# A change to a kernel

A Trainium2 kernel in raw Bass. Each change is traced through the code before it is run; then its result is given, and at the end why.

## The inputs

From the reference program:

~~~python
kernel_name = 'mk_seq_postln_d1_jaxref_r8_d1e1ea'
~~~

The reference program's inputs, by name, type and shape:

~~~text
L0_attn_x: float32 [2, 1024, 256]
L0_attn_wq_w: float32 [256, 256]
L0_attn_wq_b: float32 [256]
L0_attn_wk_w: float32 [64, 256]
L0_attn_wk_b: float32 [64]
L0_attn_wv_w: float32 [64, 256]
L0_attn_wv_b: float32 [64]
L0_attn_cp_w: float32 [256, 256]
L0_attn_cp_b: float32 [256]
L0_ffn_gate_w: float32 [16, 256]
L0_ffn_gate_b: float32 [16]
L0_ffn_w1_shared: float32 [256, 176]
L0_ffn_w2_shared: float32 [176, 256]
L0_ffn_w3_shared: float32 [256, 176]
L0_ffn_w1_routed: float32 [16, 256, 176]
L0_ffn_w2_routed: float32 [16, 176, 256]
L0_ffn_w3_routed: float32 [16, 256, 176]
~~~

## The kernel

This version passes the check below. Parts that the changes do not touch are left out, as marked.

~~~python
from contextlib import ExitStack
import concourse.bass as bass
import numpy as np
from concourse import mybir
F32 = mybir.dt.float32
F32R = mybir.dt.float32r
BF16 = mybir.dt.bfloat16
U16 = mybir.dt.uint16
U32 = mybir.dt.uint32
ALU = mybir.AluOpType
ACT = mybir.ActivationFunctionType
AX_X = mybir.AxisListType.X
P = 128
B, T, C = 2, 1024, 256
NH, G = 16, 4
NKV = NH // G
HD = C // NH
KVW = NKV * HD
KC = C // P
TT = T // P
HALF = 512
NHALF = T // HALF
TH = HALF // P
NE, HID, TOPK = 16, 176, 4
# ... lines 25 to 28 left out
EPS = 1e-5
NEG = -1e30
I32 = mybir.dt.int32
GROUPS = B * T // HALF
# ... lines 33 to 39 left out
assert NHALF * NKV == TT
NREST = 4
WLOADQ, WLOADK, WLOADS1, WLOADS2 = 2, 5, 3, 4
WARM = 9
NT = B * TT
# ... lines 45 to 53 stand in the diff
EARLY = 4
NFULL = ((GROUPS - 1) * HALF * TOPK - NE * (P - 1)) // P // 4 * 4
NPAIR = NRP + NSHP
# ... lines 57 to 69 stand in the diff
NK = len(HEADGROUPS)
def max_units(q):
# ... lines 72 to 111 left out
    after = {("wA", 0, 3): [("evac", 0)]}
# ... lines 113 to 118 left out
    after[("wU", 2)] = [("pv", NK // B - 1, len(exp_steps(1)) - 1)]
    after[("wU", 5)] = [("qload", s) for s in range(NK // 2)]
    after[("wU", 7)] = [("pv", 11, len(exp_steps(HEADGROUPS[11][1])) - 1)]
    after[("wU", 9)] = [("pv", 13, len(exp_steps(HEADGROUPS[13][1])) - 1)]
# ... lines 123 to 139 left out
    for u, _ in weight_units():
# ... lines 141 to 156 left out
STEPS_LATE = rows_steps()
LATE = [item for step in STEPS_LATE for item in step]
# ... lines 159 to 162 left out
def count(*kinds):
    return {item: n + 1 for n, item in enumerate(i for i in SEQ + LATE if i[0] in kinds)}
S_NO, T_NO = count(*S_KINDS), count(*T_KINDS)
LAST_NORM = [i for i in SEQ if i[0] == "norm"][-1]
BEFORE_LATE = {"S": sum(i[0] in S_KINDS for i in SEQ), "T": sum(i[0] in T_KINDS for i in SEQ)}
PV_NO, EVAC_NO = count("pv"), count("evac")
PROJ_NO, CP_NO, LN_NO = count("proj"), count("cp"), count("ln")
# ... lines 170 to 176 stand in the diff
BASE, TOP = 16512, 229344
CONSTS, MASKS = 15, 10
ONES_PAIR = 1.0019378662109375
QAT = (1, 2, 0)
BOUNDED = "counted on the chip from 16 experts and 80 tiles"
WORDER = [i[1:] for i in SEQ if i[0] == "wsplit"]
AORDER = [u for u in WORDER if u[0] != "wB"]
BORDER = [u for u in WORDER if u[0] == "wB"]
def attention_moe(nc, x, wq_w, wq_b, wk_w, wk_b, wv_w, wv_b, cp_w, cp_b, gate_w, gate_b,
                  w1_shared, w2_shared, w3_shared, w1_routed, w2_routed, w3_routed,
                  rot_q, rot_k, expert_of, iota_e, out):
    xs_dram = nc.dram_tensor("xs_scratch", (NX * REG, ROW), F32, kind="Internal").ap()
    y4_dram = nc.dram_tensor("y4_scratch", (FAR, C), F32, kind="Internal").ap()
    ctx = ExitStack()
    with ctx:
        def sem(name):
            return ctx.enter_context(nc.semaphore(name))
        def pb(name, shape, dt=F32, stack=ctx):
# ... lines 195 to 201 stand in the diff
            assert place[0] <= TOP, name
            return t
        ident = sb("ident", [P, P])
        ident_b = sb("ident_b", [P, P], BF16)
        mask_b = sb("mask_b", [P, P], BF16)
# ... lines 207 to 218 stand in the diff
        iota_b = sb("iota_b", [P, NE])
        regb = sb("regb", [P, NE])
        m128 = sb("m128", [P, NE])
        one16 = sb("one16", [P, NE])
        base = sb("base", [P, NE])
# ... lines 224 to 226 left out
        top = sb("top", [P, TH, 8])
        idx = sb("idx", [P, TH, 8], U32)
# ... lines 229 to 234 left out
        slotu = sb("slotu", [P, GROUPS, TH, TOPK], U32)
# ... lines 236 to 240 left out
        E_b = sb("E_b", [P, NTILE])
# ... lines 242 to 247 left out
        st1 = sb("st1", [P, 6])
        mv1 = sb("mv1", [P, 3, 2])
        ve1 = sb("ve1", [P, 3, 1])
# ... lines 251 to 257 stand in the diff
        mv2 = sb("mv2", [P, NSHP, 2, 2])
        ve2 = sb("ve2", [P, NSHP, 2])
        rs2 = sb("rs2", [P, NSHP, 2])
# ... lines 261 to 276 stand in the diff
        at_wA = place[0]
        wA = sb("wA", [P, NX, 2, C], F32R)
        weights = place[0]
        wB = sb("wB", [P, NX, C], F32R)
        wU = sb("wU", [P, NX, 2, KC, 2 * HID], F32R)
        place[0] = at_wA
        wA_raw = sb("wA_raw", [P, NX, 2, C])
# ... lines 284 to 291 stand in the diff
        assert place[0] <= weights_end
        place[0] = weights
# ... lines 294 to 315 left out
        place[0] = wU_at + 9 * slot - 2 * G * HALF * 2 - KC * 3 * T * 2
# ... lines 317 to 324 left out
        cpT = sb("cpT", [P, KC, C])
        assert place[0] <= weights_end, (place[0], weights_end)
# ... lines 327 to 333 stand in the diff
        psX = pb("psX", [P, 2, KC, P], F32, moe)
        psH = pb("psH", [P, 2, HALF], F32, moe)
        psG = pb("psG", [P, 2, 2, P], F32, moe)
        psR2 = pb("psR2", [P, HALF], F32, moe)
# ... lines 338 to 347 left out
        s_const = sem("s_const")
# ... lines 349 to 353 left out
        s_Sfree = sem("s_Sfree")
# ... lines 355 to 369 left out
        s_rs1 = sem("s_rs1")
        s_x1 = sem("s_x1")
# ... lines 372 to 379 stand in the diff
        s_pool = sem("s_pool")
        s_w = {u: sem("s_wld_" + "_".join(map(str, u))) for u in WORDER + LASTU}
# ... lines 382 to 385 left out
        s_wlob = sem("s_wlob")
# ... lines 387 to 391 left out
        s_xs = [sem(f"s_xs{i}") for i in range(NXS)]
        s_xT = sem("s_xT")
        s_xh = sem("s_xh")
        s_xl = sem("s_xl")
        s_up = sem("s_up")
        s_h1 = sem("s_h1")
        s_z = sem("s_z")
        s_tanh = sem("s_tanh")
        s_g = sem("s_g")
# ... lines 401 to 407 left out
        s_ysc = [sem(f"s_ysc{i}") for i in range(NYS)]
        s_y4a = [sem(f"s_y4a_{i}") for i in range(NSHP)]
        s_y4b = [sem(f"s_y4b_{i}") for i in range(NSHP)]
        s_sum = sem("s_sum")
        s_added = sem("s_added")
        s_shift = sem("s_shift")
        s_st2 = sem("s_st2")
        s_var2 = sem("s_var2")
        s_rstd2 = sem("s_rstd2")
# ... lines 417 to 426 stand in the diff
            return m < EARLY or m >= EARLY + NRP
        def shared_pair(m):
            return m if m < EARLY else m - NRP
        def sum_bank(n, t):
# ... lines 431 to 441 stand in the diff
                return [a[:, u[1]:u[2], n, :] for a, n in ((wA, 0), (wA, 1), (wA_raw, 1))]
            return [a[:, u[1], n, :, :] for a, n in ((wU, 0), (wU, 1), (wU_raw, 1))]
        def loads_of(u):
            return {"wA": 2 if u[1] == 0 else 1, "wB": 4 if u[1] == 0 else 2, "wU": 2}[u[0]]
        @block.sync
        def _(sp):
            def xload(b, half):
                t0 = b * T + half * HALF
# ... lines 450 to 549 left out
            def pads(e0):
                if e0 == 0:
                    sp.wait_ge(s_bi, 1)
                _, rows = nc.values_load_multi_w_load_instructions(
# ... lines 554 to 562 left out
            for n in range(NRP):
# ... lines 564 to 567 left out
                if 2 * n == NFULL:
                    sp.wait_ge(s_Sfree, S_NO[("list", 1)])
                    sp.wait_ge(s_scat[GROUPS - 1], 16 * TH * TOPK)
                    sp.wait_ge(s_pad, 16 * NX)
                if n % 2 == 0:
# ... lines 573 to 587 stand in the diff
            for i in range(NYS):
                sp.wait_ge(s_ysc[i], 16 * len([n for n in range(MOST) if n // 2 % NYS == i]))
            y4_rows = y4_dram.rearrange("(i p k) c -> p i (k c)", p=P, k=TOPK)
            for n in range(NSHP):
                for i, s in ((2 * n, s_y4a[n]), (2 * n + 1, s_y4b[n])):
                    sp.dma_start(y4[:, i, :, :].rearrange("p k c -> p (k c)"), y4_rows[:, i, :]).then_inc(s, 16)
# ... lines 594 to 599 left out
        def _(pool):
            chain = [0]
            def link(ins):
                chain[0] += 1
                ins.then_inc(s_pool, 1)
                pool.wait_ge(s_pool, chain[0])
            for m in (ident, ident_b, mask_b, padrow):
                nc.gpsimd.memset(m[:, :], 0.0).then_inc(s_const, 1)
            for m in (tri_b, ones_b):
                nc.gpsimd.memset(m[:, :], 1.0).then_inc(s_const, 1)
            pool.wait_ge(s_const, 6)
            for m in (ident, ident_b):
                nc.gpsimd.affine_select(out=m[:, :], in_=m[:, :], compare_op=ALU.not_equal, fill=1.0, base=0,
                                        pattern=[[-1, P]], channel_multiplier=1).then_inc(s_const, 1)
            nc.gpsimd.affine_select(out=mask_b[:, :], in_=mask_b[:, :], compare_op=ALU.is_ge, fill=NEG, base=0,
                                    pattern=[[-1, P]], channel_multiplier=1).then_inc(s_const, 1)
# ... lines 616 to 627 stand in the diff
            nc.gpsimd.iota(j128[:, :], pattern=[[0, 1]], base=0, channel_multiplier=P,
                           allow_small_or_imprecise_dtypes=True).then_inc(s_const, 1)
            nc.gpsimd.memset(KS[1][:, :, :].bitcast(F32), ONES_PAIR).then_inc(s_ones[1], 1)
            nc.gpsimd.memset(V[1][:, :, :, HD:2 * HD], 1.0).then_inc(s_ones[1], 1)
            def scatter_rows(b, q, n):
# ... lines 633 to 661 stand in the diff
                if kind == "split":
                    _, b, m, half = item
                    n = PROJ_NO[("proj", b, m, half)] - 1
                    rows = KVW if m == 0 else P
                    part = (kp if m == 0 else qp[:, m - 1, :, :])[:, :, half * HALF:(half + 1) * HALF]
                    pool.wait_ge(s_part2, n + 1)
                    nc.gpsimd.tensor_tensor(part[:, 2, :], rest[0:rows, n % NREST, :], part[:, 1, :], ALU.subtract).then_inc(s_part3, 1)
                elif kind == "norm":
# ... lines 670 to 674 left out
                    row = x1[:, tile_of(b, i), :]
                    nc.gpsimd.tensor_tensor(row, row, cpb_b[:, :], ALU.add).then_inc(s_res, 1)
                elif item in SEL_NO:
                    _, k, n, _ = item
                    pool.wait_ge(s_Tfree, T_NO[item])
                    blk = prob[:, (PV_NO[("pv", k, n)] - 1) % NPROB, :, 0:P]
                    nc.gpsimd.affine_select(out=blk, in_=blk, compare_op=ALU.is_ge, fill=0.0, base=0,
                                            pattern=[[0, G], [1, P]], channel_multiplier=-1).then_inc(s_diag, 1)
# ... lines 683 to 723 left out
            for n in range(NRP):
                send(n)
                if NSCAT + n < TH * TOPK:
                    scatter_rows(B - 1, NHALF - 1, NSCAT + n)
            def token_rows(n, t):
                i = 2 * n + t
                pool.wait_ge((s_y4a, s_y4b)[t][n], 16)
                link(nc.gpsimd.tensor_tensor(y4[:, i, 0:2, :], y4[:, i, 0:2, :], y4[:, i, 2:4, :], ALU.add))
                link(nc.gpsimd.tensor_tensor(y4[:, i, 0, :], y4[:, i, 0, :], y4[:, i, 1, :], ALU.add))
# ... lines 733 to 747 stand in the diff
                act.dma_start(bq_n[:, m:m + 1], wq_b[m * P:(m + 1) * P].rearrange("(p a) -> p a", a=1)).then_inc(s_wk, 16)
# ... lines 749 to 752 left out
            def run(item):
# ... lines 754 to 756 left out
                if kind == "st":
                    _, k, n, h = item
                    c0 = exp_steps(HEADGROUPS[k][1])[n][1]
                    step = PV_NO[("pv", k, n)] - 1
# ... lines 761 to 806 left out
                elif kind == "split":
                    _, b, m, half = item
                    n = PROJ_NO[("proj", b, m, half)] - 1
                    rows = KVW if m == 0 else P
                    part = (kp if m == 0 else qp[:, m - 1, :, :])[:, :, half * HALF:(half + 1) * HALF]
                    act.wait_ge(s_Sfree, S_NO[("proj", b, m, half)])
                    nc.scalar.copy(part[:, 1, :], rest[0:rows, n % NREST, :]).then_inc(s_part2, 1)
                elif kind == "yT":
                    act.wait_ge(s_T, T_NO[item])
                    nc.scalar.copy(yT[:, item[2] % 2, :, :], ps[:, 0:C].rearrange("p (k t) -> p k t", k=KC)).then_inc(s_Tfree, 1)
                elif kind == "ln":
# ... lines 818 to 825 stand in the diff
                    if k:
                        act.wait_ge(s_mrow, 16 * k)
                    act.wait_ge(s_T, T_NO[item])
                    nc.scalar.copy(MT[:, :], ps[0:MROWS * G * TH, :].bitcast(BF16)[:, 0:P]).then_inc(s_Tfree, 1)
                elif kind == "x1T":
                    _, b, i = item
# ... lines 832 to 839 stand in the diff
                    elif h and i % TH == 0:
# ... lines 841 to 850 stand in the diff
                    nc.scalar.activation(lg[:, :, :], lg[:, :, :], ACT.Tanh, scale=0.5).then_inc(s_th, 1)
                elif kind == "wsplit":
                    u = item[1:]
                    act.wait_ge(s_w[u], 16 * loads_of(u))
                    if u[0] == "wB":
                        if u[1]:
                            act.wait_ge(s_wlob, BORDER.index(u))
                        nc.scalar.copy(wBt[KB2:P, 0:u[2] - u[1], :], wB_raw[KB2:P, u[1]:u[2], :])
                        nc.scalar.copy(wB[0:KB2, u[1]:u[2], :], wB_raw[0:KB2, u[1]:u[2], :]).then_inc(s_whi, 1)
                    else:
                        hi, lo, raw = weight_part(u)
                        nc.scalar.copy(hi, raw).then_inc(s_whi, 1)
# ... lines 863 to 889 stand in the diff
                    act.wait_ge(s_down, m - 1)
                nc.scalar.copy(gh[:, m % 2, :, :, :], psG[:, :, :, :]).then_inc(s_gh, 1)
            def scaled(m):
                if shared(m):
                    return
                n = m - EARLY
# ... lines 896 to 899 left out
                for t, done in enumerate((s_y0, s_y1)):
                    nc.scalar.activation(ys[:, n % NYS, t, :], psY[:, t, 0:C], ACT.Identity,
                                         scale=sel[:, n % NSEL, t, 0:1]).then_inc(done, 1)
            act.wait_ge(s_pv, len(PV_NO))
            for i in range(-2, NPAIR + 2):
# ... lines 905 to 916 left out
                if 0 <= i + 1 < NPAIR:
# ... lines 918 to 920 left out
                for u in LAST_AT.get(i, ()):
# ... lines 922 to 930 stand in the diff
        @block.vector
        def _(dve):
            chain = [0]
            def link(ins):
                chain[0] += 1
                ins.then_inc(s_dve, 1)
                dve.wait_ge(s_dve, chain[0])
            nc.vector.memset(KS[0][:, :, :].bitcast(F32), ONES_PAIR).then_inc(s_ones[0], 1)
# ... lines 939 to 955 stand in the diff
                if kind in S_KINDS:
                    dve.wait_ge(s_S, S_NO[item])
                    ps = psR if item in LATE else psS[:, (S_NO[item] - 1) % 4, :]
# ... lines 959 to 968 left out
                if kind == "proj":
                    _, b, m, half = item
                    n = PROJ_NO[item] - 1
                    rows = KVW if m == 0 else P
# ... lines 973 to 1001 left out
                elif kind == "norm":
# ... lines 1003 to 1006 left out
                    if k:
                        dve.wait_ge(s_Sfree, S_NO[("norm", k - 1)])
# ... lines 1009 to 1011 left out
                    nc.vector.tensor_tensor(y[q][:, :, g * KVW:(g + 1) * KVW].rearrange("p i (h d) -> p i h d", h=G),
                                            ps[:, :, :, 0:HD], rc4.to_broadcast([P, TH, G, HD]), ALU.mult).then_inc(s_Sfree, 1)
                elif kind == "cp":
                    _, b, i = item
                    n = CP_NO[item] - 1
# ... lines 1017 to 1026 stand in the diff
                    src = ps[:, C:C + TH * NE] if item in LATE else ps[:, 0:TH * NE]
                    nc.vector.tensor_copy(lg[:, :, :], src.rearrange("p (i e) -> p i e", i=TH)).then_inc(s_Sfree, 1)
# ... lines 1029 to 1037 stand in the diff
                    for i in range(TH):
                        last = nc.vector.max(out=top[:, i, :], in_=lg[:, i, :])
                    link(last)
# ... lines 1041 to 1054 stand in the diff
                    tile_rows(True)
                elif kind == "rank":
                    _, b, q = item
                    h = b * NHALF + q
                    link(nc.vector.tensor_tensor(slotf[:, :, :], ps[:, 0:TH * NE].rearrange("p (i e) -> p i e", i=TH),
                                                 base[:, :].unsqueeze(1).to_broadcast([P, TH, NE]), ALU.add))
                    nc.vector.tensor_tensor(base[:, :], ps[:, TH * NE:TH * NE + NE], base[:, :], ALU.add).then_inc(s_Sfree, 1)
# ... lines 1062 to 1094 left out
            def tile_rows(rest_of):
# ... lines 1096 to 1108 left out
                nc.vector.tensor_copy(rep[:, 1, :], er[:, 3:4].to_broadcast([P, P])).then_inc(s_rep, 1)
# ... lines 1110 to 1114 left out
                    link(nc.vector.tensor_tensor(du[:, :], nu[:, 1:NE + 1], nu[:, 0:NE], ALU.subtract))
            for item in SEQ:
# ... lines 1117 to 1126 stand in the diff
                if m:
                    dve.wait_ge(s_g, m)
                nc.vector.tensor_tensor(z[:, :, :], h1[:, :, :], psH[:, :, HID:2 * HID], ALU.mult).then_inc(s_z, 1)
            def gated(m):
                dve.wait_ge(s_tanh, m + 1)
                dve.wait_ge(s_z, m + 1)
                if m:
# ... lines 1134 to 1142 stand in the diff
                nc.vector.tensor_tensor(gl[:, m % 2, :, :, :], psG[:, :, :, :], gh[:, m % 2, :, :, :].bitcast(F32),
# ... lines 1144 to 1163 stand in the diff
                    return
                dve.wait_ge(s_down, m + 1)
                n = shared_pair(m)
                if n == 0 or n >= EARLY:
                    for h in range(GROUPS - 1 if n == 0 else GROUPS):
                        dve.wait_ge(s_scat[h], 16 * TH * TOPK)
                for t, s in enumerate((s_y0, s_y1)):
                    row = x1[:, 2 * n + t, :]
                    nc.vector.scalar_tensor_tensor(out=row, in0=psY[:, t, 0:C], scalar=0.5, in1=row,
                                                   op0=ALU.mult, op1=ALU.add).then_inc(s, 1)
            for i in range(-2, NPAIR + 2):
# ... lines 1175 to 1178 left out
                if i + 2 < NPAIR:
                    low_rows(i + 2)
                    if not shared(i + 2):
                        if 2 * (i + 2 - EARLY) in (0, NFULL):
                            dve.wait_ge(s_Sfree, S_NO[("list", int(i + 2 > EARLY))])
# ... lines 1184 to 1188 left out
                if 0 <= i < NPAIR:
                    low_gated(i)
                for item in late(i, 1):
# ... lines 1192 to 1228 stand in the diff
            pe.wait_ge(s_const, 6)
            for n in range(WARM):
                mm(psS[:, 0, :], ones_b[:, :], ones_b[:, :].unsqueeze(1).to_broadcast([P, HALF // P, P]), start=True, stop=True)
            pe.wait_ge(s_const, MASKS)
# ... lines 1233 to 1420 left out
            pe.wait_ge(s_Sfree, BEFORE_LATE["S"])
            pe.wait_ge(s_evac, NK)
            experts = {}
# ... lines 1424 to 1438 stand in the diff
            def up(m):
                if m == 0:
                    pe.wait_ge(s_wlo, 1 + max(AORDER.index(u) for u in (("wU", 0), ("wA", 0, 3))))
                    pe.wait_ge(s_wlob, 1)
                if m == EARLY:
                    pe.wait_ge(s_wlo, len(AORDER))
                    pe.wait_ge(s_wlob, len(BORDER))
# ... lines 1446 to 1449 left out
                if not shared(m) and (m - EARLY) % 2 == 0:
                    n = m - EARLY
                    _, e = nc.values_load_multi_w_load_instructions(
# ... lines 1453 to 1456 left out
                if m:
                    pe.wait_ge(s_z, m)
                for t in tiles_of(m):
# ... lines 1460 to 1466 stand in the diff
                pe.wait_ge(s_g, m + 1)
                if m:
# ... lines 1469 to 1518 left out
    half = HD // 2
# ... lines 1520 to 1550 left out
~~~

## The check

Each version is built for the chip and then run in the instruction-level simulator with its race detector on. The run must end, and the outputs must be finite and agree with the reference within bounds. A version can fail by a data race, a semaphore race, a deadlock, NaN or inf, wrong values, a read of memory that it has not written, or a refusal by the build. The simulator fills memory that was never written with NaN and refuses most reads of bytes that still belong to an earlier tile. The race detector takes semaphore waits and drains, with what follows from them, as order. Queue order serves between TensorE's matmuls and transposes, except in the row-tile case below; on another engine it does not order a compute instruction's write after an earlier compute instruction's read, whatever the distance. It also counts as data races, when nothing orders them, two engines on one PSUM bank and 32-partition quadrant, reads included; two matmuls from different row tiles of one tiling mode into one bank and quadrant; and two Pool instructions in which different Q7 cores both read or both write the same 16 partitions, the cores being counted from each operand's start partition. A wait on an engine's compute instruction covers its earlier compute instructions. Most reads of SBUF or PSUM bytes last written under another tensor's name are refused, padding included.

## Change 1, to the kernel above

~~~diff
--- before.py
+++ after.py
@@ -45,9 +45,8 @@
 NX = NE + 1
 KA, KB, KB2 = P, HID - P, 64
 REG = B * T + P
-META = 8
-HALFROW = C + 2 * META
-ROW = HALFROW
+META = 3 * TOPK
+ROW = C + META
 NTILE = 2 * -(-(B * T * TOPK // P + NE) // 2)
 NRP = NTILE // 2
 NSHP = NT // 2
@@ -57,13 +56,17 @@
 LASTR = EARLY + NRP - 1
 MOST = (B * T * TOPK - P) // P + NE
 assert MOST == NTILE - 1
-ADDER = (("pool", "pool"), ("pe", "pe"), ("pool", "dve"), ("pe", "pool"), ("dve", "pe"), ("pool", "pe"), ("dve", "pe"), ("dve", "pe"))
+ADDER = (("pool", "pool"), ("pe", "pe"), ("dve", "pool"), ("pe", "dve"), ("pe", "pool"), ("pe", "dve"), ("pe", "pool"), ("pe", "pe"))
 SUMS = [(n, t) for n in range(NSHP) for t in range(2) if ADDER[n][t] == "pe"]
 FIRST_LATE = [s for s in SUMS if s[0] >= 2][0]
 POOLED = [(n, t) for n in range(NSHP) for t in range(2) if ADDER[n][t] == "pool"]
-POWS_AFTER = {(2, 0): (0, 1), (3, 1): (2, 3), (5, 0): (4,)}
+UNITS = [((n, 0), (n, 1)) for n in range(NSHP - 1)] + [((NSHP - 1, t),) for t in range(2)]
+POWS_AFTER = {(0, 1): (0,), (2, 1): (1, 2), (4, 1): (3, 4)}
+DVE_ORDER = [("sum", 2, 0), ("stat", 0), ("stat", 1), ("shift", 0), ("sum", 3, 1), ("shift", 1), ("stat", 2), ("stat", 3), ("shift", 2),
+             ("sum", 5, 1), ("stat", 4), ("shift", 3), ("shift", 4), ("stat", 5), ("stat", 6), ("shift", 5), ("stat", 7), ("shift", 6),
+             ("stat", 8), ("shift", 7), ("shift", 8)]
 FAR = B * T * TOPK
-NXS, NYS, NSEL = 4, 2, 6
+NXS, NYS, NSEL = 3, 2, 6
 NSCAT = 8
 PAD0 = 5
 HEADGROUPS = [(b, q, g) for b in range(B) for q in range(NHALF) for g in range(NKV)]
@@ -170,7 +173,6 @@
 SEL_NO = {item: n + 1 for n, item in enumerate(
     i for i in SEQ if i[0] == "st" and i[3] == G - 1 and exp_steps(HEADGROUPS[i[1]][1])[i[2]][2])}
 LASTCP = ("cp", B - 1, TT - 1)
-XT_NO = {m: n + 1 for n, m in enumerate(m for m in range(NPAIR) if m < EARLY or m >= EARLY + NRP)}
 UNDER = 5
 LAST_AT = {-2: LASTU[0:1], -1: LASTU[1:3], 0: LASTU[3:UNDER], 1: LASTU[UNDER:]}
 LOWS_AFTER = {1: LASTU[0:1], 2: LASTU[1:2], 3: LASTU[2:]}
@@ -195,7 +197,7 @@
             return stack.enter_context(nc.psum_tensor(name, shape, dt))
         place = [BASE]
         def sb(name, shape, dt=F32):
-            width = 2 if dt in (BF16, U16) else 4
+            width = 2 if dt is BF16 else 4
             size = -(-int(np.prod(shape[1:])) * width // 32) * 32
             t = nc.alloc_sbuf_tensor_at(name, shape, dt, offset=place[0])
             place[0] += size
@@ -207,12 +209,8 @@
         tri_b = sb("tri_b", [P, P], BF16)
         ones_b = sb("ones_b", [P, P], BF16)
         eps_pow = sb("eps_pow", [P, TH])
-        x1 = sb("x1", [P, NT, C])
-        x1p = sb("x1p", [P, TH, 2, HALFROW], U16)
+        x1row = sb("x1row", [P, NT, ROW])
         padrow = sb("padrow", [P, ROW])
-        idf = sb("idf", [P, TH, TOPK])
-        wts = sb("wts", [P, TH, TOPK])
-        dtab = sb("dtab", [P, NT, TOPK])
         cpb_b = sb("cpb_b", [P, C])
         gwT = sb("gwT", [P, KC, NE])
         gb_b = sb("gb_b", [P, NE])
@@ -251,7 +249,6 @@
         rs1 = sb("rs1", [P, 3, 1])
         sh1 = sb("sh1", [P, 3, 1])
         prs = sb("prs", [P, 2, 2, TOPK])
-        xm = sb("xm", [P, NXS, 2, 2, META])
         sel = sb("sel", [P, NSEL, 2, 2])
         dst = sb("dst", [P, NSEL, 2], U32)
         st2 = sb("st2", [P, 2, 6])
@@ -261,16 +258,15 @@
         sh2 = sb("sh2", [P, NSHP, 2])
         work = place[0]
         xh = sb("xh", [P, 2, 2, KC, P], F32R)
-        at_xl = place[0]
-        xl = sb("xl", [P, NXS, 2, KC, P], F32R)
+        xl = sb("xl", [P, 2, 2, KC, P], F32R)
         h1 = sb("h1", [P, 2, HID])
         z = sb("z", [P, 2, HID])
+        t_ = sb("t", [P, 2, HID])
         w_ = sb("w", [P, 2, 2 * P])
         gh = sb("gh", [P, 2, 2, 2, P], F32R)
         gl = sb("gl", [P, 2, 2, 2, P], F32R)
+        x1L = sb("x1L", [P, 2, KC, P])
         work_end = place[0]
-        place[0] = at_xl
-        xsT = sb("xsT", [P, NXS, 2, KC, 2 * P], U16)
         place[0] = work
         prob = sb("prob", [P, NPROB, G, HALF])
         place[0] = max(place[0], work_end)
@@ -284,8 +280,8 @@
         wB_raw = sb("wB_raw", [P, NX, C])
         wU_raw = sb("wU_raw", [P, NX, 2, KC, 2 * HID])
         weights_end = place[0]
+        xs = sb("xs", [P, NXS, 2, ROW])
         ys = sb("ys", [P, NYS, 2, C])
-        x1L = sb("x1L", [P, 2, KC, P])
         moe_end = place[0]
         place[0] = weights_end - NX * 2 * KC * 2 * HID * 4 + 2 * KC * 2 * HID * 4
         y4 = sb("y4", [P, NT, TOPK, C])
@@ -327,7 +323,9 @@
         place[0] = weights_end
         x1T = sb("x1T", [P, KC, HALF])
         wBt = sb("wBt", [P, 3, C], F32R)
-        place[0] = max(place[0], moe_end)
+        assert place[0] <= moe_end
+        place[0] = moe_end
+        r = sb("r", [P, 2, C])
         rc = sb("rc", [P, G * TH])
         moe = ExitStack()
         psR = pb("psR", [P, HALF], F32, moe)
@@ -372,8 +370,6 @@
         s_logits = sem("s_logits")
         s_th = sem("s_th")
         s_pick = sem("s_pick")
-        s_plane = sem("s_plane")
-        s_meta = sem("s_meta")
         s_slot = sem("s_slot")
         s_scat = [sem(f"s_scat{i}") for i in range(GROUPS)]
         s_dve = sem("s_dve")
@@ -417,10 +413,8 @@
         s_norm2 = sem("s_norm2")
         s_out = sem("s_out")
         block = ctx.enter_context(nc.Block())
-        x1f = x1p[:, :, :, :].rearrange("p i h c -> p (i h c)").bitcast(F32).rearrange("p (i h c) -> p i h c", i=TH, h=2)
-        xsf = xsT[:, :, :, :, :].rearrange("p n t k c -> p (n t k c)").bitcast(F32).rearrange(
-            "p (n t k c) -> p n t k c", n=NXS, t=2, k=KC)
-        xs16 = xs_dram.bitcast(U16)
+        x1 = x1row[:, :, 0:C]
+        ID, WT, DT = slice(C, C + TOPK), slice(C + TOPK, C + 2 * TOPK), slice(C + 2 * TOPK, ROW)
         def tile_of(b, i):
             return b * TT + i
         def shared(m):
@@ -431,11 +425,6 @@
             c = slice(0, C) if t else slice(C, 2 * C)
             return (psR[:, c], psR2[:, c], psX[:, 1 - t, :, :].rearrange("p k t -> p (k t)"),
                     psG[:, 1 - t, :, :].rearrange("p k t -> p (k t)"), psH[:, 0, c], psH[:, 1, c], psY[:, 0, c], psY[:, 1, c])[n]
-        def planes(engine, to, row):
-            src = row.bitcast(U16).rearrange("p (c h) -> p h c", h=2)
-            if engine is nc.scalar:
-                return engine.copy(to, src)
-            return engine.tensor_copy(to, src)
         def weight_part(u):
             kind = u[0]
             if kind == "wA":
@@ -573,15 +562,11 @@
                     _, rows = nc.values_load_multi_w_load_instructions(
                         RI[0:1, 2 * n:2 * n + 4], engines=(mybir.EngineType.SP,), min_val=0, max_val=NX * REG - P,
                         skip_runtime_bounds_check_because=BOUNDED)
-                sp.wait_ge(s_up, EARLY + n - NXS + 1)
                 if n >= NXS:
+                    sp.wait_ge(s_xT, EARLY + n - NXS + 1)
                     sp.wait_ge(s_sel, n - NXS + 1)
                 for t in range(2):
-                    at = bass.ds(rows[2 * (n % 2) + t], P)
-                    sp.dma_start_transpose(xsT[:, (EARLY + n) % NXS, t, :, :],
-                                           xs16[at, :].rearrange("r (h c) -> (r h) c", h=2)[:, 0:C]).then_inc(s_xs[n % NXS], 16)
-                    sp.dma_start(xm[:, n % NXS, t, :, :],
-                                 xs_dram[at, :].rearrange("r (h c) -> r h c", h=2)[:, :, P:P + META]).then_inc(s_xs[n % NXS], 16)
+                    sp.dma_start(xs[:, n % NXS, t, :], xs_dram[bass.ds(rows[2 * (n % 2) + t], P), :]).then_inc(s_xs[n % NXS], 16)
                 if 0 <= n - PAD0 < NE // 2:
                     pads(2 * (n - PAD0))
             sp.wait_ge(s_up, EARLY + NRP)
@@ -616,12 +601,12 @@
             nc.gpsimd.affine_select(out=tri_b[:, :], in_=tri_b[:, :], compare_op=ALU.is_ge, fill=0.0, base=-1,
                                     pattern=[[1, P]], channel_multiplier=-1).then_inc(s_const, 1)
             nc.gpsimd.memset(eps_pow[:, :], -0.5).then_inc(s_const, 1)
-            nc.gpsimd.memset(padrow[:, :].rearrange("p (h c) -> p h c", h=2)[:, :, P:P + TOPK], -1.0).then_inc(s_const, 1)
+            nc.gpsimd.memset(padrow[:, ID], -1.0).then_inc(s_const, 1)
             pool.dma_start(cp_n[:, :, :], cp_w.rearrange("(m p) c -> p m c", p=P)).then_inc(s_wload2, 16)
             pool.dma_start(cpb_b[:, :], cp_b.partition_broadcast(P)).then_inc(s_wload2, 16)
             pool.dma_start(gb_b[:, :], gate_b.partition_broadcast(P)).then_inc(s_wload2, 16)
             pool.dma_start(iota_b[:, :], iota_e.partition_broadcast(P)).then_inc(s_wload2, 16)
-            nc.gpsimd.iota(dtab[:, :, :], pattern=[[P * TOPK, NT], [1, TOPK]], base=-FAR, channel_multiplier=TOPK,
+            nc.gpsimd.iota(x1row[:, :, DT], pattern=[[P * TOPK, NT], [1, TOPK]], base=-FAR, channel_multiplier=TOPK,
                            allow_small_or_imprecise_dtypes=True).then_inc(s_const, 1)
             nc.gpsimd.iota(jcol[:, :], pattern=[[0, 1]], base=0, channel_multiplier=1,
                            allow_small_or_imprecise_dtypes=True).then_inc(s_const, 1)
@@ -633,29 +618,11 @@
                 h = b * NHALF + q
                 i, k = divmod(n, TOPK)
                 if n == 0:
+                    pool.wait_ge(s_slot, h + 1)
                     pool.wait_ge(s_const, CONSTS)
-                    if h:
-                        pool.wait_ge(s_scat[h - 1], 16 * TH * TOPK)
-                    pool.wait_ge(s_pick, h + 1)
-                    for half in range(2):
-                        nc.gpsimd.tensor_copy(x1f[:, :, half, P:P + TOPK].rearrange("p i (k a) -> p i k a", a=2),
-                                              idf[:, :, 2 * half:2 * half + 2].unsqueeze(3).to_broadcast([P, TH, 2, 2]))
-                    t0 = tile_of(b, q * TH)
-                    for half in range(2):
-                        field = x1f[:, :, half, P + TOPK:P + META].rearrange("p i (k a) -> p i k a", a=2)
-                        nc.gpsimd.tensor_copy(field[:, :, :, 1], dtab[:, t0:t0 + TH, 2 * half:2 * half + 2])
-                    pool.wait_ge(s_slot, h + 1)
-                    for half in range(2):
-                        field = x1f[:, :, half, P + TOPK:P + META].rearrange("p i (k a) -> p i k a", a=2)
-                        nc.gpsimd.tensor_copy(field[:, :, :, 0], wts[:, :, 2 * half:2 * half + 2]).then_inc(s_meta, 1)
-                    pool.wait_ge(s_meta, 2 * (h + 1))
-                if k == 0:
-                    if (b, q) != (B - 1, NHALF - 1):
-                        planes(nc.gpsimd, x1p[:, i, :, 0:C], x1[:, tile_of(b, q * TH + i), :]).then_inc(s_plane, 1)
-                    pool.wait_ge(s_plane, TH * h + i + 1)
                 nc.gpsimd.indirect_dma_start(
-                    xs16, bass.IndirectOffsetOnAxis(ap=slotu[:, h, i, k:k + 1], axis=0),
-                    x1p[:, i, :, :].rearrange("p h c -> p (h c)"), None, bounds_check=NX * REG - 1,
+                    xs_dram, bass.IndirectOffsetOnAxis(ap=slotu[:, h, i, k:k + 1], axis=0),
+                    x1row[:, tile_of(b, q * TH + i), :], None, bounds_check=NX * REG - 1,
                     oob_is_err=False).then_inc(s_scat[h], 16)
             def run(item):
                 kind = item[0]
@@ -733,15 +700,17 @@
                 if n >= EARLY:
                     pool.wait_ge((s_y0, s_y1)[t], n + NRP + 1)
                 nc.gpsimd.tensor_tensor(x1[:, i, :], x1[:, i, :], y4[:, i, 0, :], ALU.add).then_inc(s_added, 1)
-            def rstd(n):
-                pool.wait_ge(s_var2, n + 1)
-                nc.gpsimd.tensor_tensor(rs2[:, n, :], ve2[:, n, :], eps_pow[:, 0:2], ALU.pow).then_inc(s_rstd2, 1)
+            def rstd(u):
+                n, t0 = UNITS[u][0]
+                c = slice(t0, t0 + len(UNITS[u]))
+                pool.wait_ge(s_var2, u + 1)
+                nc.gpsimd.tensor_tensor(rs2[:, n, c], ve2[:, n, c], eps_pow[:, 0:len(UNITS[u])], ALU.pow).then_inc(s_rstd2, 1)
             for n, t in POOLED:
                 token_rows(n, t)
                 for before in POWS_AFTER.get((n, t), ()):
                     rstd(before)
-            for n in range(5, NSHP):
-                rstd(n)
+            for u in range(5, len(UNITS)):
+                rstd(u)
         @block.scalar
         def _(act):
             for m in range(KC):
@@ -818,8 +787,7 @@
                     _, b, i = item
                     n = LN_NO[item] - 1
                     act.wait_ge(s_rstd, n + 1)
-                    row = x1[:, tile_of(b, i), :]
-                    nc.scalar.activation(row, row, ACT.Identity, scale=rs1[:, n % 3, 0:1],
+                    nc.scalar.activation(x1[:, tile_of(b, i), :], r[:, n % 2, :], ACT.Identity, scale=rs1[:, n % 3, 0:1],
                                          bias=sh1[:, n % 3, 0:1]).then_inc(s_x1, 1)
                 elif kind == "mrow":
                     k = item[1]
@@ -832,8 +800,6 @@
                     h = b * NHALF + i // TH
                     to = x1T[:, :, (i % TH) * P:(i % TH + 1) * P]
                     if item in LATE:
-                        if i % TH == 0:
-                            act.wait_ge(s_wlob, len(BORDER))
                         if i % TH >= 2:
                             act.wait_ge(s_logits, i % TH - 1)
                         to = x1L[:, i % 2, :, :]
@@ -841,10 +807,6 @@
                         act.wait_ge(s_S, S_NO[("gate",) + divmod(h - 1, NHALF)])
                     act.wait_ge(s_T, T_NO[item])
                     nc.scalar.copy(to, ps[:, 0:C].rearrange("p (k t) -> p k t", k=KC)).then_inc(s_Tfree, 1)
-                    if item in LATE:
-                        act.wait_ge(s_scat[GROUPS - 2], 16 * TH * TOPK)
-                        act.wait_ge(s_x1, LN_NO[("ln", b, i)])
-                        planes(nc.scalar, x1p[:, i % TH, :, 0:C], x1[:, tile_of(b, i), :]).then_inc(s_plane, 1)
                 elif kind == "route":
                     _, b, q = item
                     act.wait_ge(s_Sfree, S_NO[("gate", b, q)])
@@ -863,27 +825,26 @@
             for item in SEQ:
                 run(item)
             def split_rows(m):
-                if shared(m):
-                    act.wait_ge(s_xT, XT_NO[m])
-                    src = psX[:, :, :, :]
-                else:
-                    n = m - EARLY
-                    act.wait_ge(s_xs[n % NXS], 64 * (n // NXS + 1))
-                    src = xsf[:, m % NXS, :, :, :]
+                act.wait_ge(s_xT, m + 1)
                 if m >= 2:
                     act.wait_ge(s_up, m - 1)
-                nc.scalar.copy(xh[:, m % 2, :, :, :], src).then_inc(s_xh, 1)
+                nc.scalar.copy(xh[:, m % 2, :, :, :], psX[:, :, :, :]).then_inc(s_xh, 1)
             def first_hidden(m):
                 if m:
-                    act.wait_ge(s_g, m)
+                    act.wait_ge(s_z, m)
+                    act.wait_ge(s_tanh, m)
                 act.wait_ge(s_up, m + 1)
                 nc.scalar.copy(h1[:, :, :], psH[:, :, 0:HID]).then_inc(s_h1, 1)
             def tanh(m):
-                act.wait_ge(s_z, m + 1)
+                if m:
+                    act.wait_ge(s_g, m)
                 if shared(m):
                     act.wait_ge(s_h1, m + 1)
-                src = h1 if shared(m) else z
-                nc.scalar.activation(h1[:, :, :], src[:, :, :], ACT.Tanh, scale=0.5).then_inc(s_tanh, 1)
+                    src = h1
+                else:
+                    act.wait_ge(s_z, m + 1)
+                    src = z
+                nc.scalar.activation(t_[:, :, :], src[:, :, :], ACT.Tanh, scale=0.5).then_inc(s_tanh, 1)
             def split_gated(m):
                 act.wait_ge(s_gT, m + 1)
                 if m >= 2:
@@ -922,9 +883,9 @@
                     act.wait_ge(s_w[u], 32)
                     hi, lo, raw = weight_part(u)
                     nc.scalar.copy(hi, raw).then_inc(s_whi2, 1)
-            for n in range(NSHP):
-                act.wait_ge(s_shift, n + 1)
-                for t in range(2):
+            for u, unit in enumerate(UNITS):
+                act.wait_ge(s_shift, u + 1)
+                for n, t in unit:
                     row = x1[:, 2 * n + t, :]
                     nc.scalar.activation(row, sum_bank(n, t) if (n, t) in SUMS else row, ACT.Identity, scale=rs2[:, n, t:t + 1],
                                          bias=sh2[:, n, t:t + 1]).then_inc(s_norm2, 1)
@@ -939,17 +900,18 @@
             nc.vector.memset(V[0][:, :, :, HD:2 * HD], 1.0).then_inc(s_ones[0], 1)
             nc.vector.memset(one16[:, :], 1.0)
             nc.vector.memset(nu[:, :], 0.0)
-            def route_hits():
+            def route_hits(tiles):
+                idf = x1row[:, tiles, ID]
                 link(nc.vector.tensor_tensor(
                     hit[:, :, :, :], iota_b[:, :].unsqueeze(1).unsqueeze(1).to_broadcast([P, TH, TOPK, NE]),
-                    idf[:, :, :].unsqueeze(3).to_broadcast([P, TH, TOPK, NE]), ALU.is_equal))
+                    idf.unsqueeze(3).to_broadcast([P, TH, TOPK, NE]), ALU.is_equal))
                 with nc.allow_low_precision("0 or 1 and their sums below 2, exact in bf16"):
                     nc.vector.tensor_reduce(out=pick[:, :, :], in_=hit[:, :, :, :].rearrange("p i k e -> p i e k"),
                                             op=ALU.add, axis=AX_X).then_inc(s_pick, 1)
-            def route_shares():
+            def route_shares(tiles):
                 link(nc.vector.tensor_reduce(out=tsum[:, :, 0], in_=top[:, :, 0:TOPK], op=ALU.add, axis=AX_X))
                 link(nc.vector.reciprocal(trec[:, :, :], tsum[:, :, :]))
-                nc.vector.scalar_tensor_tensor(out=wts[:, :, :], in0=top[:, :, 0:TOPK], scalar=0.5,
+                nc.vector.scalar_tensor_tensor(out=x1row[:, tiles, WT], in0=top[:, :, 0:TOPK], scalar=0.5,
                                                in1=trec[:, :, :].to_broadcast([P, TH, TOPK]), op0=ALU.mult, op1=ALU.mult)
             def run(item):
                 kind = item[0]
@@ -1017,10 +979,9 @@
                     if n >= 2:
                         dve.wait_ge(s_x1, n - 1)
                     dve.wait_ge(s_res, b * TT + i + 1)
-                    row = x1[:, tile_of(b, i), :]
-                    nc.vector.tensor_tensor(row, ps[:, 0:C], row, ALU.add).then_inc(s_Sfree, 1)
+                    nc.vector.tensor_tensor(r[:, n % 2, :], ps[:, 0:C], x1[:, tile_of(b, i), :], ALU.add).then_inc(s_Sfree, 1)
                     dve.wait_ge(s_Sfree, S_NO[item])
-                    link(nc.vector.bn_stats(st1[:, :], row))
+                    link(nc.vector.bn_stats(st1[:, :], r[:, n % 2, :]))
                     link(nc.vector.bn_aggr(mv1[:, n % 3, :], st1[:, :]))
                     nc.vector.tensor_scalar(ve1[:, n % 3, :], mv1[:, n % 3, 1:2], EPS, None, ALU.add).then_inc(s_var, 1)
                 elif kind == "gate":
@@ -1029,9 +990,9 @@
                 elif kind == "route":
                     _, b, q = item
                     h = b * NHALF + q
+                    t0 = tile_of(b, q * TH)
+                    tiles = slice(t0, t0 + TH)
                     dve.wait_ge(s_th, h + 1)
-                    if h:
-                        dve.wait_ge(s_meta, 2 * h)
                     link(nc.vector.scalar_tensor_tensor(
                         out=lg[:, :, :], in0=lg[:, :, :], scalar=0.5,
                         in1=gb_b[:, :].unsqueeze(1).to_broadcast([P, TH, NE]), op0=ALU.mult, op1=ALU.add))
@@ -1041,14 +1002,14 @@
                     for i in range(TH):
                         last = nc.vector.max_index(out=idx[:, i, :], in_max=top[:, i, :], in_values=lg[:, i, :])
                     link(last)
-                    link(nc.vector.tensor_copy(idf[:, :, :], idx[:, :, 0:TOPK]))
+                    link(nc.vector.tensor_copy(x1row[:, tiles, ID], idx[:, :, 0:TOPK]))
                     if item not in LATE:
-                        route_hits()
-                        route_shares()
-                elif kind == "hits":
-                    route_hits()
-                elif kind == "shares":
-                    route_shares()
+                        route_hits(tiles)
+                        route_shares(tiles)
+                elif kind in ("hits", "shares"):
+                    _, b, q = item
+                    t0 = tile_of(b, q * TH)
+                    (route_hits if kind == "hits" else route_shares)(slice(t0, t0 + TH))
                 elif kind == "counts":
                     tile_counts(True)
                 elif kind == "tiles":
@@ -1117,10 +1078,7 @@
                 run(item)
             def low_rows(m):
                 dve.wait_ge(s_xh, m + 1)
-                if m >= NXS:
-                    dve.wait_ge(s_up, m - NXS + 1)
-                src = psX[:, :, :, :] if shared(m) else xsf[:, m % NXS, :, :, :]
-                nc.vector.tensor_tensor(xl[:, m % NXS, :, :, :], src, xh[:, m % 2, :, :, :].bitcast(F32),
+                nc.vector.tensor_tensor(xl[:, m % 2, :, :, :], psX[:, :, :, :], xh[:, m % 2, :, :, :].bitcast(F32),
                                         ALU.subtract).then_inc(s_xl, 1)
             def product(m):
                 dve.wait_ge(s_h1, m + 1)
@@ -1134,9 +1092,9 @@
                     dve.wait_ge(s_gT, m)
                 else:
                     dve.wait_ge(s_gzero, 1)
-                nc.vector.scalar_tensor_tensor(out=w_[:, :, 0:HID], in0=h1[:, :, :], scalar=1.0, in1=z[:, :, :],
+                nc.vector.scalar_tensor_tensor(out=w_[:, :, 0:HID], in0=t_[:, :, :], scalar=1.0, in1=z[:, :, :],
                                                op0=ALU.add, op1=ALU.mult)
-                nc.vector.scalar_tensor_tensor(out=w_[:, :, KA + KB2:KA + KB2 + KB], in0=h1[:, :, KA:HID], scalar=1.0,
+                nc.vector.scalar_tensor_tensor(out=w_[:, :, KA + KB2:KA + KB2 + KB], in0=t_[:, :, KA:HID], scalar=1.0,
                                                in1=z[:, :, KA:HID], op0=ALU.add, op1=ALU.mult).then_inc(s_g, 1)
             def low_gated(m):
                 dve.wait_ge(s_gh, m + 1)
@@ -1144,20 +1102,19 @@
                                         ALU.subtract).then_inc(s_gl, 1)
             def match(n):
                 j = n % NSEL
-                dve.wait_ge(s_xs[n % NXS], 64 * (n // NXS + 1))
+                dve.wait_ge(s_xs[n % NXS], 32 * (n // NXS + 1))
                 if n >= NSEL:
                     dve.wait_ge(s_y0, EARLY + n - NSEL + 1)
                     dve.wait_ge(s_y1, EARLY + n - NSEL + 1)
                     dve.wait_ge(s_ysc[n % NYS], 32 * ((n - NSEL) // NYS + 1))
                 for t in range(2):
+                    row = xs[:, n % NXS, t, :]
                     last = nc.vector.scalar_tensor_tensor(
-                        out=prs[:, t, :, :], in0=xm[:, n % NXS, t, :, 0:TOPK],
-                        scalar=E_b[:, 2 * n + t:2 * n + t + 1], in1=xm[:, n % NXS, t, :, TOPK:META],
+                        out=prs[:, t, :, :], in0=row[:, ID].unsqueeze(1).to_broadcast([P, 2, TOPK]),
+                        scalar=E_b[:, 2 * n + t:2 * n + t + 1], in1=row[:, C + TOPK:ROW].rearrange("p (a k) -> p a k", a=2),
                         op0=ALU.is_equal, op1=ALU.mult)
                 link(last)
-                link(nc.vector.tensor_reduce(out=sel[:, j, :, :],
-                                             in_=prs[:, :, :, :].rearrange("p t h (k a) -> p t a (h k)", a=2),
-                                             op=ALU.add, axis=AX_X))
+                link(nc.vector.tensor_reduce(out=sel[:, j, :, :], in_=prs[:, :, :, :], op=ALU.add, axis=AX_X))
                 nc.vector.tensor_scalar(dst[:, j, :], sel[:, j, :, 1], float(FAR), None, ALU.add).then_inc(s_sel, 1)
             def scaled(m):
                 if not shared(m):
@@ -1192,37 +1149,44 @@
                     run(item)
                 if i - 1 == LASTR:
                     scaled(LASTR)
-            def token_sums(n):
-                for t in range(2):
-                    i = 2 * n + t
-                    row = x1[:, i, :]
+            def token_rows(n, t):
+                i = 2 * n + t
+                row = x1[:, i, :]
+                dve.wait_ge((s_y4a, s_y4b)[t][n], 16)
+                link(nc.vector.tensor_tensor(y4[:, i, 0:2, :], y4[:, i, 0:2, :], y4[:, i, 2:4, :], ALU.add))
+                link(nc.vector.tensor_tensor(y4[:, i, 0, :], y4[:, i, 0, :], y4[:, i, 1, :], ALU.add))
+                link(nc.vector.tensor_tensor(row, row, y4[:, i, 0, :], ALU.add))
+            def statistics(u):
+                for n, t in UNITS[u]:
+                    row = x1[:, 2 * n + t, :]
                     if ADDER[n][t] == "pe":
-                        dve.wait_ge(s_sum, max(SUMS.index(u) for u in SUMS if u[0] == n) + 1)
+                        dve.wait_ge(s_sum, SUMS.index((n, t)) + 1)
                         row = sum_bank(n, t)
                     elif ADDER[n][t] == "pool":
                         dve.wait_ge(s_added, POOLED.index((n, t)) + 1)
-                    else:
-                        dve.wait_ge((s_y4a, s_y4b)[t][n], 16)
-                        link(nc.vector.tensor_tensor(y4[:, i, 0:2, :], y4[:, i, 0:2, :], y4[:, i, 2:4, :], ALU.add))
-                        link(nc.vector.tensor_tensor(y4[:, i, 0, :], y4[:, i, 0, :], y4[:, i, 1, :], ALU.add))
-                        link(nc.vector.tensor_tensor(row, row, y4[:, i, 0, :], ALU.add))
                     last = nc.vector.bn_stats(st2[:, t, :], row)
                 link(last)
-                for t in range(2):
+                for n, t in UNITS[u]:
                     last = nc.vector.bn_aggr(mv2[:, n, t, :], st2[:, t, :])
                 link(last)
-                nc.vector.tensor_scalar(ve2[:, n, :], mv2[:, n, :, 1], EPS, None, ALU.add).then_inc(s_var2, 1)
-            def shifts(n):
-                dve.wait_ge(s_rstd2, n + 1)
-                nc.vector.scalar_tensor_tensor(out=sh2[:, n, :], in0=mv2[:, n, :, 0], scalar=-1.0, in1=rs2[:, n, :],
+                n, t0 = UNITS[u][0]
+                c = slice(t0, t0 + len(UNITS[u]))
+                nc.vector.tensor_scalar(ve2[:, n, c], mv2[:, n, c, 1], EPS, None, ALU.add).then_inc(s_var2, 1)
+            def shifts(u):
+                n, t0 = UNITS[u][0]
+                c = slice(t0, t0 + len(UNITS[u]))
+                dve.wait_ge(s_rstd2, u + 1)
+                nc.vector.scalar_tensor_tensor(out=sh2[:, n, c], in0=mv2[:, n, c, 0], scalar=-1.0, in1=rs2[:, n, c],
                                                op0=ALU.mult, op1=ALU.mult).then_inc(s_shift, 1)
             dve.wait_ge(s_y0, NPAIR)
             dve.wait_ge(s_y1, NPAIR)
-            for n in range(NSHP):
-                token_sums(n)
-                if n:
-                    shifts(n - 1)
-            shifts(NSHP - 1)
+            for step in DVE_ORDER:
+                if step[0] == "sum":
+                    token_rows(step[1], step[2])
+                elif step[0] == "stat":
+                    statistics(step[1])
+                else:
+                    shifts(step[1])
         @block.tensor
         def _(pe):
             mm = nc.tensor.matmul
@@ -1424,15 +1388,19 @@
             def tiles_of(m):
                 return range(1 if m == LASTR else 2)
             def rows_back(m):
-                if not shared(m):
-                    return
                 if m:
                     pe.wait_ge(s_xl, m)
-                pe.wait_ge(s_x1, NT if m >= EARLY else 2 * EARLY)
-                n = shared_pair(m)
+                if shared(m):
+                    pe.wait_ge(s_x1, NT if m >= EARLY else 2 * EARLY)
+                    n = shared_pair(m)
+                    src = x1row[:, 2 * n:2 * n + 2, :]
+                else:
+                    n = m - EARLY
+                    pe.wait_ge(s_xs[n % NXS], 32 * (n // NXS + 1))
+                    src = xs[:, n % NXS, :, :]
                 for t in tiles_of(m):
                     for k in range(KC):
-                        last = nc.tensor.transpose(psX[:, t, k, :], x1[:, 2 * n + t, k * P:(k + 1) * P], ident[:, :])
+                        last = nc.tensor.transpose(psX[:, t, k, :], src[:, t, k * P:(k + 1) * P], ident[:, :])
                 last.then_inc(s_xT, 1)
             def expert(m, t):
                 return slice(0, 1) if shared(m) else bass.ds(experts[m][t], 1)
@@ -1460,7 +1428,7 @@
                     e = expert(m, t)
                     parts = [(a, k, n) for a, n in ((xh, 0), (xh, 1), (xl, 0)) for k in range(KC)]
                     for a, k, n in parts:
-                        last = mm(psH[:, t, 0:2 * HID], a[:, m % (2 if a is xh else NXS), t, k, :], wU[:, e, n, k, :],
+                        last = mm(psH[:, t, 0:2 * HID], a[:, m % 2, t, k, :], wU[:, e, n, k, :],
                                   start=((a, k, n) == parts[0]), stop=((a, k, n) == parts[-1]))
                 last.then_inc(s_up, 1)
             def gated_back(m):
~~~

### Trace

1. The diff in its own order.
 - Constants: META 8 → 12, ROW 272 → 268, NXS 4 → 3. ADDER and POWS_AFTER are redrawn; UNITS and DVE_ORDER are new; XT_NO is gone.
 - SBUF: `x1row` replaces x1, x1p, idf, wts and dtab. xm and xsT go. xl drops to 2 slots. `t_`, `r` and `xs` are new, and x1L moves into the work area.
 - Semaphores: s_plane and s_meta go.
 - SP: one plain load per tile instead of a transpose plus an xm load. The wait on s_up becomes s_xT, only for n >= 3.
 - Pool: pads, iota and scatter use x1row; rstd goes by unit.
 - ACT: ln reads r, late x1T loses its waits and planes, split_rows always reads psX, tanh writes t_, and the final norm goes by unit.
 - DVE: routing fields, cp into r, low_rows, gated, match, and the tail as token_rows, statistics and shifts.
 - PE: rows_back transposes every pair; xl is indexed m % 2.

2. Space. The fixed area before is 16384+4352+1088+64+64+256+512 = 22720 bytes. After, it is 17152+1072 = 18224, so −4496. Above weights_end, before: max(x1T+wBt = 7168, ys+x1L = 6144) = 7168. After: xs 6432 + ys 4096 + r 2048 = 12576, so +5408. The work area's end falls from 25344 to 24704 at most. Net growth is at most 912 bytes. The full total cannot be formed from the printed lines. `assert place[0] <= moe_end` holds: 7168 <= 10528.

3. Scatter fields. DVE writes ID and WT, then slots; Pool waits `s_slot, h + 1` before issuing the DMA, which covers earlier DVE instructions. DT comes from the iota, covered by `s_const, CONSTS`. Does the row hold its C columns by then? The slots follow from route, from the gate, and from x1T of that row, so the ln write precedes. Later writes to x1 in the shared-pair `scaled` wait for s_scat on the printed lines. Closed.

4. match. in0 is [P,2,4] broadcast from ID, and in1 is C+4..268 split as (2,4), so [P,2,4] too. The reduction over k gives [P,2,2], with share at a=0 and destination at a=1. s_xs gets 32 per pair, and both waits use 32*(n//3+1). At most one pair per slot is in flight, because SP waits s_xT and s_sel for n−3. For n=3: s_xT >= 5 is m=4, which is n=0. Correct.

5. xs lies over x1T (0..4096) and wBt (4096..7168). Slot 1 spans 2144..4288 and slot 2 4288..6432. Does SP wait for the last wBt use before n=1? The lines ahead of the loads are left out; no finding. x1L lies over prob, and PE's late gate work follows the PV work on its queue; ACT waits `s_pv, len(PV_NO)` before the moe loop, where late items run.

6. moe loop. rows_back(m) waits s_xl >= m, so low_rows(m−1) has read psX, and it waited for s_xh. xl[m%2] is overwritten after s_xh m+1, which follows ACT's `s_up, m - 1`; up(m−2) is done. first_hidden waits s_z m and s_tanh m, so both readers of h1 are finished. t_ is rewritten after s_g >= m. z is rewritten after s_g >= m, and tanh(m−1) came before gated(m−1). All ordered.

7. cp and ln. r[n%2] is rewritten after s_x1 >= n−1, meaning ln n−2 is done. bn_stats reads r after waiting its own s_Sfree. Fine.

8. Tail deadlock check. POOLED is (0,0),(0,1),(2,1),(4,1),(6,1). Pool runs two rows, rstd 0, (2,1), rstd 1,2, (4,1), rstd 3,4, (6,1), rstd 5..8. DVE: stat 0 needs s_added 2; shift 1 needs rstd 1, which needs s_var2 2, set by stat 1. stat 2 needs s_added 3, behind rstd 0 only. stat 4 needs 4, behind rstd 2, whose s_var2 3 comes from stat 2. stat 6 needs 5, behind rstd 4 and stat 4. No cycle.

9. Tail banks. SUMS is (1,0),(1,1),(3,0),(4,0),(5,0),(6,0),(7,0),(7,1). sum_bank(1,0) = psR2[:, 256:512] and sum_bank(1,1) = psR2[:, 0:256]. psR2 is 512 fp32, one 2 KiB bank. Likewise (7,0) and (7,1) are both halves of psY[:,1,:].
 - The removed wait was `max(SUMS.index(u) for u in SUMS if u[0] == n) + 1`: for n=1 both tiles waited for 2, for n=7 both for 8.
 - The new wait is `SUMS.index((n, t)) + 1`: (1,0) waits for 1, and (7,0) for 7.

10. Can PE still be writing psR2 when stat 1 reads (1,0)? With s_sum = 1, DVE issues bn_stats on columns 256..511, while PE may be in the matmuls of (1,1), columns 0..255 of that bank, all quadrants. Does anything else order them? stat 0's s_added waits come from Pool, which waits on y4 loads and not on s_sum. The PE sum lines are left out, but the diff does not change them. Had PE waited for DVE's read of (1,0) before writing (1,1), the earlier version would deadlock, since its DVE waited for both. So no such wait exists there. The remaining escape is an s_sum increment placed only after both tiles; the old index+1 counting points to one increment per tile. The Trainium skill's PSUM page says TensorE writing and VectorE reading one bank and quadrant collide even at disjoint columns.

11. The same at the end: stat 7 waits s_sum >= 7 and reads psY bank 1 while (7,1) is written there. ACT against DVE in that bank is handled: stat 8 precedes shift 7 in DVE_ORDER, and ACT's norm waits s_shift 8. Only the PE side is open.

12. Weighing. Routing, loads and the moe loop hold on the printed lines; the space total and the xs/wBt overlap stay unseen. The weakened s_sum wait leaves PE and DVE unordered on psR2, then on psY bank 1. The forecast is a data race by PSUM bank, first at stat 1, with doubt from the unseen PE sum loop.

Verdict before the run: it fails with a data race (chance of passing: 35 in 100).

### Result

The version failed with a data race.

~~~text
PsumBankConflict: PSUM bank conflict (core 0): DVE READ(psR2) and the earlier PE WRITE(psR2) both use PSUM bank 5, partitions 0-31, and nothing orders them: the earlier instruction is PE instruction #3213 and engine DVE is only synchronized with PE instructions through #3208.
Prior Instruction I-14888 :  PE Matmult out=[dt.float32@psR2_set:[[512, 128], [1, 256]]] in=[dt.float32@y4_120_set+3840:[[16384, 128], [1, 256]], dt.float32@ident_49_set:[[128, 128], [1, 128]]] start_tensor_calc=False stop_tensor_calc=True tile_size=(128, 128) tile_position=(0, 0)  update:S[s_sum]++1
Current Instruction I-6523 : DVE BNStats wait:S[s_sum]>=1 out=[dt.float32@st2_97_set:[[12, 128], [1, 6]]] in=[dt.float32@psR2_set+256:[[512, 128], [1, 256]]] 
~~~

## Trying a fix

Step 10 found this fault. DVE's BNStats waits only `s_sum` >= 1 and reads columns 256..511 of psR2; PE instruction #3213 writes columns 0..255 of the same bank 5. DVE is synchronized with PE only through #3208. Step 11 names the same slip in psY.

~~~diff
--- before.py
+++ after.py
@@ -1161,5 +1161,5 @@
                     row = x1[:, 2 * n + t, :]
                     if ADDER[n][t] == "pe":
-                        dve.wait_ge(s_sum, SUMS.index((n, t)) + 1)
+                        dve.wait_ge(s_sum, max(SUMS.index(s) for s in SUMS if s[0] == n) + 1)
                         row = sum_bank(n, t)
                     elif ADDER[n][t] == "pool":
~~~

The counts become 2 for both tiles of pair 1 and 8 for both tiles of pair 7, so PE has finished each shared bank before DVE reads it. Pairs 3 to 6 have one PE tile each and keep their counts. SBUF and semaphore totals are unchanged. A later PE sum waiting on something behind these statistics would deadlock, but the old kernel used the same pair waits. A second tail fault remains the main risk. Chance of passing: 91 in 100.

The patched version passed the check.

The pass confirms that the pair wait orders the reads of `psR2` and adds no deadlock. The patched version was not run on a chip. The patch cures the fault. Pair 7's half is not proven alone, since the failing run never reached it.

The forecast's "the old kernel used the same pair waits" holds for the expression, but in that kernel it joined two PE sums at pair 1 only: at pair 7 only (7,1) was a PE sum, waiting for 7. So for pair 7 the old kernel was no evidence against a deadlock. The PE sum loop is left out, and it is the pass that settles this.

`statistics(7)` loses its overlap with (7,1). A separate bank in `sum_bank` could keep it.

## Why change 1 failed

The deciding rule is on the PSUM page of the Trainium skill: a TensorE write and a VectorE read of one bank and quadrant must be ordered, even on disjoint columns.

Before the change, `max(...) + 1` over the tiles of one n protected pair 1. Pair 7 needed no such protection, because its other tile was summed on DVE.

A chip can be harmed too, where the read and the write meet in time: the PSUM page gives `PSUM_COLLISION`, status 1004 and mostly wrong data for the reader. This was not run on a chip.

The trace in hindsight. The forecast before the first run was right. Step 10 decided it, with the banks and the new waits of step 9, and the message shows the per-tile increment that step 10 inferred from the old index+1 counting, the PE sum lines being left out.

Step 2 is false in "17152+1072 = 18224, so −4496": `sb` rounds to 32 bytes, so padrow takes 1088, the sum is 18240 and the change −4480. Its "at most 912 bytes" is therefore 928.

Step 1 is false in saying that the pads use `x1row`: the pad memset still writes `padrow`, now as `padrow[:, ID]`. It is also false in saying that the late x1T "loses its waits": it keeps those on `s_logits` and `s_T`, and loses those on `s_wlob`, `s_scat` and `s_x1`. Nothing rests on either.

Step 9 is false in "for n=7 both for 8" for the removed code: n = 7 was `("dve", "pe")`, SUMS had 7 entries, and only (7,1) waited, for 7.

Step 11's second fault, on `psY[:, 1, :]`, was not reached in the failing run. The patched version closes it by waiting for 8 at both tiles. Its pass also settles, for the check, step 2's space doubt and step 5's doubt over `xs` and `wBt`, both of which rested on left-out lines.

To carry over. When a wait for several matmul results is split into one wait per tile, check whether the tiles share a PSUM bank and quadrant: the read of one half must be ordered against the matmuls that write the other half, by a wait on one side or the other, or the halves need different banks.
